# A change to a kernel

A Trainium2 kernel in raw Bass. Each change is traced through the code before it is run; then its result is given, and at the end why.

## The inputs

From the reference program:

~~~python
kernel_name = 'mk_decoder_postln_d1_seqx_r8_2cd312'
~~~

The reference program's inputs, by name, type and shape:

~~~text
x: float32 [16, 256, 128]
ctx_768: float32 [16, 64, 96]
mask_BxS_bk0: bool [16, 256]
L0_attn_Wq: float32 [128, 128]
L0_attn_bq: float32 [128]
L0_attn_Wk: float32 [128, 128]
L0_attn_bk: float32 [128]
L0_attn_Wv: float32 [128, 128]
L0_attn_bv: float32 [128]
L0_attn_gamma: float32 [128]
L0_attn_beta: float32 [128]
L0_xattn_Wq: float32 [128, 128]
L0_xattn_Wkv: float32 [256, 96]
L0_ffn_ln1_w: float32 [2, 128]
L0_ffn_ln1_b: float32 [2, 128]
L0_ffn_ln2_w: float32 [2, 128]
L0_ffn_ln2_b: float32 [2, 128]
L0_ffn_wq: float32 [2, 128, 128]
L0_ffn_wk: float32 [2, 128, 128]
L0_ffn_wv: float32 [2, 128, 128]
L0_ffn_wo: float32 [2, 128, 128]
L0_ffn_bq: float32 [2, 128]
L0_ffn_bk: float32 [2, 128]
L0_ffn_bv: float32 [2, 128]
L0_ffn_bo: float32 [2, 128]
L0_ffn_gate_w: float32 [2, 128, 8]
L0_ffn_gate_b: float32 [2, 8]
L0_ffn_e_w1: float32 [2, 8, 128, 512]
L0_ffn_e_b1: float32 [2, 8, 512]
L0_ffn_e_w2: float32 [2, 8, 512, 128]
L0_ffn_e_b2: float32 [2, 8, 128]
~~~

## The kernel

This version passes the check below. Parts that the changes do not touch are left out, as marked.

~~~python
from contextlib import ExitStack
import numpy as np
import concourse.bass as bass
from concourse import mybir
ALU = mybir.AluOpType
ACT = mybir.ActivationFunctionType
AX = mybir.AxisListType
F32 = mybir.dt.float32
F32R = mybir.dt.float32r
BF16 = mybir.dt.bfloat16
U8 = mybir.dt.uint8
U32 = mybir.dt.uint32
P = 128
B = 16
T = 256
NT = T // P
C = 128
H = 16
# ... lines 19 to 22 left out
E = 8
FF = 512
FC = FF // P
K2 = 2
# ... lines 27 to 29 left out
MROW = S4 * HROWS
MREND = MROW + 8
PASSES = B // 2
# ... lines 33 to 35 left out
LANES = 3
RING = 12
# ... lines 38 to 58 left out
        self.outputs = self.attend + self.n + PV_LAG
# ... lines 60 to 62 left out
class Signal:
    def __init__(self, sem, units, per=1):
        self.sem, self.before, total = sem, [], 0
        for unit in units:
            self.before.append(total)
            total += per if isinstance(per, int) else per.get(unit.kind, 0)
    def at(self, g, n=1):
        return self.before[g] + n
class LaneSignal:
    def __init__(self, sems, units, per):
        self.sems, self.value, totals = sems, [], [0] * len(sems)
        for g, unit in enumerate(units):
            totals[g % len(sems)] += 16 * (per if isinstance(per, int) else per.get(unit.kind, 0))
            self.value.append(totals[g % len(sems)])
    def sem(self, g):
        return self.sems[g % len(self.sems)]
    def at(self, g):
        return self.value[g]
class Bank:
    def __init__(self, tensor):
        self.tensor, self.sem, self.value = tensor, None, 0
# ... lines 84 to 87 left out
        self.sem, self.value = sem, value
class LoopSignal:
    def __init__(self, sem, lane):
        self.sem, self.lane, self.base, self.per = sem, lane, 0, 0
    def begin(self, per):
        self.base += PASSES * self.per
        self.per = per
    def at(self, n):
        return self.lane.p * self.per + (self.base + n)
class Lane:
# ... lines 98 to 101 left out
        self.loaded = self.counted("loaded")
        self.tok_ready = self.counted("tok_ready")
        self.transposed = self.counted("transposed")
        self.src_ready = self.counted("src_ready")
        self.split_ready = self.counted("split_ready")
        self.res_ready = self.counted("res_ready")
        self.res_stored = self.counted("res_stored")
        self.ln_var = self.counted("ln_var")
        self.ln_rstd = self.counted("ln_rstd")
        self.dve_step = self.counted("dve_step")
        self.gate_ready = self.counted("gate_ready")
        self.gate_diff = self.counted("gate_diff")
        self.gate_w = self.counted("gate_w")
        self.hidden_ready = self.counted("hidden_ready")
        self.gelu_done = self.counted("gelu_done")
        self.expert_y = self.counted("expert_y")
        self.acc_done = self.counted("acc_done")
        self.expert_chosen = self.counted("expert_chosen")
        self.expert_loaded = self.counted("expert_loaded")
        self.gate_row = self.counted("gate_row")
        self.sums_ready = self.counted("sums_ready")
        self.gate_bcast = self.counted("gate_bcast")
        self.dve_steps = 0
    def counted(self, name):
        signal = LoopSignal(self.ctx.enter_context(self.nc.semaphore(f"{self.name}_{name}")), self)
        self.sig[name] = signal
        return signal
    def begin_phase(self, per):
        for s, signal in self.sig.items():
            signal.begin(per.get(s, 0))
    def sb(self, name, shape, dtype=F32):
        return self.ctx.enter_context(self.nc.sbuf_tensor(f"{self.name}_{name}", shape, dtype))
def interleave(stages):
    waiting, live = sorted(stages, key=lambda stage: stage[0]), []
    slot = waiting[0][0]
    while waiting or live:
        while waiting and waiting[0][0] <= slot:
            live.append(waiting.pop(0))
        live.sort(key=lambda stage: stage[1])
        for stage in list(live):
            try:
                next(stage[2])
            except StopIteration:
                live.remove(stage)
        slot += 1
def rest(slots):
    for _ in range(slots):
        yield
def decoder(nc, ins, out):
    top = ExitStack()
    with top:
        def semaphore(name):
            return top.enter_context(nc.semaphore(name))
        def const(name, shape, dtype=F32):
            return top.enter_context(nc.sbuf_tensor(name, shape, dtype))
        sem_setup_dma, sem_late_dma = semaphore("setup_loaded"), semaphore("late_weights_loaded")
        sem_w1_hi, sem_setup, sem_setup_pool = (semaphore(n) for n in ("w1_hi_ready", "setup_step", "setup_pool_step"))
        lanes = [Lane(n, top, nc) for n in ("even", "odd")]
        held_dve, held_pool, held_sp = (semaphore(f"held_{e}") for e in ("dve", "pool", "sp"))
        banks = [top.enter_context(nc.psum_tensor(n, [P, 512], F32))
                 for n in ("scores0", "scores1", "scores2", "weights0", "weights1", "values", "tokens", "mixed")]
        score_banks, weight_banks, OB, tokens, mixed = banks[0:3], banks[3:5], banks[5], banks[6], banks[7]
        for L, own in zip(lanes, (banks[0:4], banks[4:8])):
            L.R, L.OB, L.M = own[0:2], own[2], own[3]
        scratch_x2 = [nc.dram_tensor(f"scratch_x2_{n}", [PASSES, P, NT, C], F32).ap() for n in range(2)]
        scratch_a = [nc.dram_tensor(f"scratch_a_{n}", [PASSES, P, NT, C], F32).ap() for n in range(2)]
# ... lines 168 to 170 left out
        def token_major(dram, lane, p):
            pairs = dram.rearrange("(p l) (n t) c -> l p t n c", l=2, t=P)
            return pairs[lane][bass.ds(p, 1)].rearrange("o t n c -> t (o n) c")
        def scratch(drams, lane, p):
            return drams[lane][bass.ds(p, 1)].rearrange("o t n c -> t (o n) c")
        ident = const("ident", [P, P])
        ones2 = const("ones2", [P, P], F32R)
        minus_half = const("minus_half", [P, NT])
# ... lines 179 to 186 left out
        K = [const(f"keys{n}", [P, H, T], F32R) for n in range(LANES)]
# ... lines 188 to 190 left out
        probs = const("probs", [P, RING, 512])
        W = const("parts", [P, 4, 2 * T], F32R)
        QK = const("queries_keys_taken", [P, 2 * T])
        srcT = [const(f"srcT{n}", [P, T]) for n in range(LANES)]
        keeprows = [const(f"keeprows{n}", [P, T], F32R) for n in range(2)]
        xin = [const(f"xin{n}", [P, NT, C]) for n in range(LANES)]
        resid = [const(f"resid{n}", [P, NT, C]) for n in range(LANES)]
        tok = [const(f"tok{n}", [P, NT, C]) for n in range(2)]
# ... lines 199 to 202 left out
        AO = [const(f"ao{n}", [P, NT, C]) for n in range(2)]
        res = [const(f"res{n}", [P, NT, C]) for n in range(2)]
# ... lines 205 to 210 left out
        norms = {n: [const(f"{what}_{n}", [P, NT] + more) for what, more in
                     (("stats", [6]), ("meanvar", [2]), ("vareps", []), ("rstd", []))] for n in ("pre", "post", "last")}
        for n, L in enumerate(lanes):
# ... lines 214 to 220 left out
            L.logits = L.sb("logits", [P, NT, E])
            L.top = L.sb("top", [P, NT, E])
            L.index = L.sb("index", [P, NT, E], U32)
            L.indexf = L.sb("indexf", [P, NT, E])
            L.diff = L.sb("diff", [P, NT])
            L.tanh = L.sb("tanh", [P, NT])
            L.gate2 = L.sb("gate2", [P, NT, K2])
            L.picked = L.sb("picked", [P, NT, K2, E])
            L.cw = L.sb("cw", [P, NT, E])
            L.hsum = L.sb("hsum", [P, 1])
# ... lines 231 to 241 left out
        for k in range(2):
            early.append((ctxT[:, :, k, :], ins["ctxT"].rearrange("b c k -> c b k")))
        early.append((pad8[:], ins["pad"].rearrange("b t n -> t b n")))
        rows = ins["rows"].shape[1]
        row_parts = const("row_parts", [P, rows], F32R)
        flat = probs[0:1].rearrange("p r n -> p (r n)")
        loaded_rows, low_rows = flat[:, 0:rows], flat[:, rows:2 * rows].bitcast(F32R)
        early.append((loaded_rows, ins["rows"]))
        place = 0
        for n, width in BIAS_ROWS:
            w[n + "_parts"] = row_parts[:, place:place + width]
            place += width
        w["m0_w1"] = const("m0_w1", [P, E, FF])
        w["m0_w2"] = const("m0_w2", [P, E, FC, C])
        w["m0_b1"] = const("m0_b1", [P, E, FC])
        w["m0_gw"] = const("m0_gw", [P, E])
        w["m0_gb"] = const("m0_gb", [P, E])
        late += [(w["m0_w1"][:, e, :], ins["m0_w1"][e]) for e in range(E)]
        late += [(w["m0_w2"][:, e], ins["m0_w2"][e]) for e in range(E)]
        late += [(w["m0_b1"][:], ins["m0_b1"]), (w["m0_gw"][:], ins["m0_gw"]),
                 (w["m0_gb"][:], ins["m0_gb"].to_broadcast([P, E]))]
        for n in ("l1_wq", "l1_wk", "l1_wv", "l1_wo"):
            w[n] = const(n, [P, C])
        for n in ("m0_lnw", "m0_lnb", "l1_bq", "l1_bk", "l1_ln1_w", "l1_ln1_b", "m1_lnw", "m1_lnb"):
            w[n] = const(n, [P, 1])
        w["m1_gw"] = const("m1_gw", [P, E])
# ... lines 268 to 273 stand in the diff
            L.g = flat[:, n * 2 * FC * T:(n + 1) * 2 * FC * T].rearrange("p (e c t) -> p e c t", e=2, c=FC)
        spare = [w[n][:].rearrange(p) for n, p in (("m0_w1", "p e f -> p (e f)"), ("m0_w2", "p e c n -> p (e c n)"))]
        for L, flat in zip(lanes, spare):
            L.w1 = flat[:, 0:K2 * FF].rearrange("p (e f) -> p e f", e=K2)
            L.w2 = flat[:, K2 * FF:2 * K2 * FF].rearrange("p (e c n) -> p e c n", e=K2, c=FC)
            flat = flat[:, 2 * K2 * FF:]
            L.b1 = flat[:, 0:K2 * FC].rearrange("p (e c) -> p e c", e=K2)
            L.b2 = flat[:, K2 * FC:K2 * FC + K2 * C].rearrange("p (e n) -> p e n", e=K2)
        def ones_against_maxima(dve, n, heads=S4):
            for a in range(heads):
                i = dve.tensor_scalar(K[n][MROW:MREND, 4 * a:4 * a + 4, :],
                                      max_rows[MROW:MREND, 0:1, None].to_broadcast([MREND - MROW, S4, T]),
                                      max_rows[MROW:MREND, 1 + a:2 + a], None, ALU.mult)
            return i
        setup_ctx = ExitStack()
        with setup_ctx, nc.Block() as block:
            hide_image = setup_ctx.enter_context(nc.sbuf_tensor("hide_image", [P, P], F32))
            max_row_part = setup_ctx.enter_context(nc.sbuf_tensor("max_row_part", [P, S4, 2], F32))
# ... lines 292 to 296 left out
            def _(pool):
# ... lines 298 to 300 left out
                pool.memset(ident[:], 0.0).then_inc(sem_setup_pool, 1)
# ... lines 302 to 306 left out
                pool.affine_select(out=max_row_part[:], in_=max_row_part[:], compare_op=ALU.not_equal, fill=1.0,
                                   base=-MROW, pattern=[[-1, S4], [-S4, 2]],
# ... lines 309 to 321 left out
            def _(dve):
# ... lines 323 to 326 left out
                for L in lanes:
                    dve.sem_inc(L.res_stored.sem, 16)
# ... lines 329 to 331 left out
                dve.tensor_reduce(max_rows[:, 1:1 + S4], max_row_part[:], AX.X, ALU.add).then_inc(sem_setup, 1)
                dve.wait_ge(sem_setup, 1)
        for L in lanes:
            L.res_stored.base = 16
        with nc.Block() as block:
# ... lines 337 to 342 left out
            def _(dve):
# ... lines 344 to 352 left out
                dve.tensor_tensor(low_rows, loaded_rows, row_parts[0:1, :].bitcast(F32),
                                  ALU.subtract).then_inc(sem_setup, 1)
                dve.wait_ge(sem_setup, 3)
        def link(L, dve, instruction, apart=False):
            L.dve_steps += 1
            instruction.then_inc(L.dve_step.sem, 1)
            if apart:
                dve.wait_ge(L.dve_step.sem, L.dve_step.at(L.dve_steps))
                dve.sem_inc(held_dve, 1)
            else:
                dve.wait_ge(L.dve_step.sem, L.dve_step.at(L.dve_steps))
        def dve_layer_norm(L, dve, z, n, normed, weight=None, offset=None, ready=None, eps=1e-5):
# ... lines 365 to 370 left out
            dve.tensor_scalar(L.vareps[:], L.meanvar[:, :, 1], eps, None, ALU.add).then_inc(L.ln_var.sem, 1)
# ... lines 372 to 378 left out
            dve.wait_ge(L.ln_rstd.sem, L.ln_rstd.at(n + 1))
# ... lines 380 to 388 left out
            else:
                i.then_inc(ready.sem, 1)
        def pool_layer_norm(L, pool, n):
            yield
            pool.wait_ge(L.ln_var.sem, L.ln_var.at(n + 1))
            pool.tensor_tensor(L.rstd[:], L.vareps[:], minus_half[:], ALU.pow).then_inc(L.ln_rstd.sem, 1)
            yield
        def pause(now, then):
            for _ in range(then - now):
                yield
        def idle(L, eng):
            yield
        def run(eng, stages, per=None, last_apart=False):
            even, odd = lanes
            def stage(L, n, p, last=False):
                L.p, L.last = p, last
                if n == 0:
                    L.dve_steps = 0
                return stages[n](L, eng)
            def turn(p, first=False, last=False):
                for n in range(len(stages)):
# ... lines 410 to 412 left out
                    else:
                        both = [stage(even, n, p, last), stage(odd, late, p if n else p - 1, last and n > 0)]
# ... lines 415 to 434 left out
        for n in range(2):
            of = lambda name: w[f"l{n}_{name}"]
# ... lines 437 to 439 left out
        for g, U in enumerate(units):
            at = first_slot[g - 1] + units[g - 1].n + (3 if units[g - 1].kind == "ctx" else 0) if g % (3 * B) else 0
            if g % (3 * B):
                last = units[g - 1]
# ... lines 444 to 449 left out
        def signal(name, per=1):
            return Signal(semaphore(name), units, per)
        def transfers(name, lanes_of, per):
            return LaneSignal([semaphore(f"{name}{n}") for n in range(lanes_of)], units, per)
        fetched, resid_loaded, stored = transfers("fetched", LANES, 1), transfers("resid_loaded", LANES, 1), transfers("stored", 2, 1)
        windows_stored, stacked = transfers("windows_stored", 2, S4), transfers("stacked", LANES, S4 + 1)
        maxrows_placed = transfers("maxrows_placed", LANES, S4)
        tok_ready, transposed, src_ready = signal("tok_ready"), signal("transposed"), signal("src_ready")
# ... lines 458 to 466 left out
        aoT_ready, aoT_taken, y_ready = (signal(n, {"ffn": 1}) for n in ("aoT_ready", "aoT_taken", "y_ready"))
        res_ready = signal("res_ready")
# ... lines 469 to 472 left out
        dve_step = semaphore("dve_step")
        dve_steps = [0]
# ... lines 475 to 480 left out
        def step(instruction):
            dve_steps[0] += 1
            instruction.then_inc(dve_step, 1)
        def settle(dve):
            dve.wait_ge(dve_step, dve_steps[0])
# ... lines 486 to 500 left out
        def sp_fetch(sp, g):
            src, by = source(g)
            if g >= LANES:
                sp.wait_ge(tok_ready.sem, tok_ready.at(g - LANES))
            if by is not None:
                sp.wait_ge(stored.sem(by), stored.at(by))
            sp.dma_start(xin[g % LANES][:], src).then_inc(fetched.sem(g), 16)
            yield
# ... lines 509 to 544 left out
        def sp_store(sp, g):
            sp.wait_ge(res_ready.sem, res_ready.at(g))
            sp.dma_start(target(g), res[g % 2][:]).then_inc(stored.sem(g), 16)
            yield
# ... lines 549 to 556 left out
        def pe_transpose(pe, g):
            X, U = tokens, units[g]
# ... lines 559 to 621 left out
        def pe_maxima(pe, g):
            X = mixed
# ... lines 624 to 692 left out
        def pe_outputs(pe, g):
            X, U = mixed, units[g]
# ... lines 695 to 722 left out
        def act_source(act, g):
            X, U = tokens, units[g]
# ... lines 725 to 735 left out
        def act_project(act, g):
            X, U = tokens, units[g]
# ... lines 738 to 804 left out
        def norm_begin(dve, which, g, z, eps, weight=None):
# ... lines 806 to 978 left out
                norm_end(dve, "last", g, normed, to).then_inc(res_ready.sem, 1)
# ... lines 980 to 1015 left out
        def pool_last(pool, g):
            yield from pool_norm(pool, "last", g)
# ... lines 1018 to 1026 left out
            def emit(eng, stages, more=()):
                interleave([(first_slot[g] + at, rank, stage(eng, g)) for g in items for at, rank, stage in stages(g)] + list(more))
# ... lines 1029 to 1049 left out
        moe_per = dict(loaded=16, tok_ready=1, transposed=1, src_ready=1, res_ready=1, res_stored=16, gate_ready=1)
        def pe_experts(L, pe, n, w1_hi, w1_lo, w2, b2rows):
            hT_hi, hT_lo = L.HI[:, 0:T], L.LO[:, 0:T]
            pe.wait_ge(L.split_ready.sem, L.split_ready.at(1))
            def outputs(e):
                pe.wait_ge(L.gelu_done.sem, L.gelu_done.at(2 * (e + 1)))
                if e >= 2:
                    pe.wait_ge(L.acc_done.sem, L.acc_done.at(e - 1))
                y = (L.OB, L.M)[e % 2]
                for t in range(NT):
                    for c in range(FC):
                        i = pe.matmul(y[:, t * C:(t + 1) * C], L.g[:, e % 2, c, t * P:(t + 1) * P], w2(e, c),
                                      start=(c == 0), stop=False)
                    i = pe.matmul(y[:, t * C:(t + 1) * C], ones2[:], b2rows(e), start=False, stop=True)
                i.then_inc(L.expert_y.sem, 1)
            for e in range(n):
                for half in range(2):
                    if e >= 1:
                        pe.wait_ge(L.gelu_done.sem, L.gelu_done.at(2 * e - 1 + half))
                    for k in range(2):
                        to, c = L.R[half][:, k * T:(k + 1) * T], 2 * half + k
# ... lines 1071 to 1073 left out
                    i.then_inc(L.hidden_ready.sem, 1)
# ... lines 1075 to 1079 left out
        def act_experts(L, act, n, b1):
            for e in range(n):
                if e >= 2:
                    act.wait_ge(L.expert_y.sem, L.expert_y.at(e - 1))
                for half in range(2):
                    act.wait_ge(L.hidden_ready.sem, L.hidden_ready.at(2 * e + half + 1))
                    for k in range(2):
                        c = 2 * half + k
                        i = act.activation(L.g[:, e % 2, c, :], L.R[half][:, k * T:(k + 1) * T], ACT.Gelu,
                                           bias=b1(e, c))
                    i.then_inc(L.gelu_done.sem, 1)
                yield
            yield
        def token_experts():
            w1, w2, b1, b2rows = (w[n] for n in ("m0_w1", "m0_w2", "m0_b1", "m0_b2_parts"))
            gw, gb, lnw, lnb = (w[n] for n in ("m0_gw", "m0_gb", "m0_lnw", "m0_lnb"))
            w1_hi, w1_lo = (K[n][:].rearrange("p h k -> p (h k)").rearrange("p (e f) -> p e f", e=E) for n in range(2))
            with nc.Block() as block:
                @block.scalar
                def _(act):
                    for e in range(E):
                        act.copy(w1_hi[:, e], w1[:, e]).then_inc(sem_w1_hi, 1)
# ... lines 1102 to 1108 left out
            per = moe_per | dict(split_ready=1, ln_var=1, ln_rstd=1, gate_diff=1, gate_w=1, hidden_ready=2 * E,
                                 gelu_done=2 * E, expert_y=E, acc_done=E, dve_step=10)
            for L in lanes:
                L.begin_phase(per)
            def dve_gate(L, dve):
                yield
                yield
                dve.wait_ge(L.loaded.sem, L.loaded.at(16))
# ... lines 1117 to 1119 left out
                dve.wait_ge(L.src_ready.sem, L.src_ready.at(1))
                link(L, dve, dve.tensor_copy(L.HI[:, 0:T], L.hT[:]))
                dve.tensor_tensor(L.LO[:, 0:T], L.hT[:], L.HI[:, 0:T].bitcast(F32),
                                  ALU.subtract).then_inc(L.split_ready.sem, 1)
                yield
                dve.wait_ge(L.gate_ready.sem, L.gate_ready.at(1))
# ... lines 1126 to 1130 left out
                dve.tensor_tensor(L.diff[:], L.top[:, :, 0], L.top[:, :, 1], ALU.subtract).then_inc(L.gate_diff.sem, 1)
# ... lines 1132 to 1137 left out
                dve.wait_ge(L.gate_w.sem, L.gate_w.at(1))
# ... lines 1139 to 1147 left out
            def weigh(L, dve, e):
                yield
                dve.wait_ge(L.expert_y.sem, L.expert_y.at(e + 1))
# ... lines 1151 to 1155 left out
                i.then_inc(L.acc_done.sem, 1)
                dve.wait_ge(L.acc_done.sem, L.acc_done.at(e + 1))
            def dve_experts(L, dve):
                dve.wait_ge(L.res_stored.sem, L.res_stored.at(0))
                for e in range(E):
                    yield from weigh(L, dve, e)
                dve.tensor_copy(L.diff[:], L.tanh[:]).then_inc(L.res_ready.sem, 1)
                yield
            def pe_gate(L, pe):
                for _ in range(4):
                    yield
                pe.wait_ge(L.tok_ready.sem, L.tok_ready.at(1))
                for t in range(NT):
                    i = pe.transpose(L.M[:, t * P:(t + 1) * P], L.tok[:, t, :], ident[:])
                i.then_inc(L.transposed.sem, 1)
                yield
                yield
                pe.wait_ge(L.src_ready.sem, L.src_ready.at(1))
                for t in range(NT):
                    i = pe.matmul(L.OB[:, t * E:(t + 1) * E], L.hT[:, t * P:(t + 1) * P], gw[:], start=True, stop=True)
                i.then_inc(L.gate_ready.sem, 1)
                yield
                yield
                yield
            def act_gate(L, act):
                for _ in range(5):
                    yield
                act.wait_ge(L.transposed.sem, L.transposed.at(1))
                act.activation(L.hT[:], L.M[:, 0:T], ACT.Identity, bias=lnb[:], scale=lnw[:]).then_inc(L.src_ready.sem, 1)
                yield
                yield
                yield
                act.wait_ge(L.gate_diff.sem, L.gate_diff.at(1))
                act.activation(L.tanh[:], L.diff[:], ACT.Tanh, scale=0.5).then_inc(L.gate_w.sem, 1)
                yield
# ... lines 1191 to 1196 left out
            def sp_load(L, sp, p):
                sp.dma_start(L.x[:], scratch(scratch_a, lanes.index(L), p)).then_inc(L.loaded.sem, 16)
            def sp_store(L, sp):
                if not L.last:
                    sp.wait_ge(L.acc_done.sem, L.acc_done.at(1))
                    sp.sem_inc(held_sp, 1)
                    sp_load(L, sp, L.p + 1)
                for _ in range(3):
                    yield
                sp.wait_ge(L.res_ready.sem, L.res_ready.at(1))
                sp.sem_inc(held_sp, 1)
                sp.dma_start(scratch(scratch_b, lanes.index(L), L.p), L.res[:]).then_inc(L.res_stored.sem, 16)
                yield
            def pool_gate(L, pool):
                yield
                yield
                yield from pool_layer_norm(L, pool, 0)
            with nc.Block() as block:
                @block.sync
                def _(sp):
# ... lines 1217 to 1219 left out
                    for L in lanes:
                        sp.wait_ge(L.res_stored.sem, L.res_stored.at(16))
                @block.tensor
                def _(pe):
                    run(pe, [pe_gate, pe_token_experts])
                @block.scalar
                def _(act):
                    run(act, [act_gate, act_token_experts])
                @block.vector
                def _(dve):
                    run(dve, [dve_gate, dve_experts], per)
                @block.gpsimd
                def _(pool):
                    run(pool, [pool_gate, idle])
        token_experts()
        with nc.Block() as block:
            @block.vector
            def _(dve):
                for n in range(2):
                    dve.memset(K[n][:].bitcast(F32), 0.0).then_inc(sem_setup, 1)
                dve.wait_ge(sem_setup, 6)
                for n in range(2):
                    i = ones_against_maxima(dve, n)
                i.then_inc(sem_setup, 1)
                dve.wait_ge(sem_setup, 7)
# ... lines 1245 to 1407 stand in the diff
def _layout(i):
    d = {"x": i["x"], "ctxT": i["ctx_768"].transpose(0, 2, 1),
         "pad": i["mask_BxS_bk0"].reshape(B, NT, P).transpose(0, 2, 1)}
    d["a_wq"], d["a_wk"], d["a_wv"] = _by_lane(i["L0_attn_Wq"]), _by_lane(i["L0_attn_Wk"]), i["L0_attn_Wv"]
    d["a_bq"] = _by_lane(i["L0_attn_bq"]).reshape(C, 1)
    d["a_bk"] = _by_lane(i["L0_attn_bk"]).reshape(1, C)
    d["a_bv"] = i["L0_attn_bv"].reshape(1, C)
    d["a_gamma"] = i["L0_attn_gamma"].reshape(1, C)
    d["a_beta"] = i["L0_attn_beta"].reshape(1, C)
    d["x_wq"] = _by_lane(i["L0_xattn_Wq"].T)
    d["x_wk"] = _by_lane(i["L0_xattn_Wkv"][:C].T)
    d["x_wv"] = i["L0_xattn_Wkv"][C:].T
    for n in range(2):
        f = lambda k: i["L0_ffn_" + k][n]
        d[f"l{n}_wq"], d[f"l{n}_wk"] = _by_lane(f("wq")), _by_lane(f("wk"))
        d[f"l{n}_wv"], d[f"l{n}_wo"] = f("wv"), f("wo")
        d[f"l{n}_bq"], d[f"l{n}_bk"] = _by_lane(f("bq")).reshape(C, 1), _by_lane(f("bk")).reshape(C, 1)
# ... lines 1425 to 1427 left out
        d[f"m{n}_gw"], d[f"m{n}_gb"] = f("gate_w"), f("gate_b").reshape(1, E)
        d[f"m{n}_w1"] = f("e_w1")
        d[f"m{n}_w2"] = f("e_w2").reshape(E, FC, P, C).transpose(0, 2, 1, 3)
        b1 = f("e_b1").reshape(E, FC, P)
        d[f"m{n}_b1"] = b1.transpose(2, 0, 1) if n == 0 else b1.transpose(0, 2, 1)
# ... lines 1433 to 1437 left out
def kernel(**inputs):
# ... lines 1439 to 1442 left out
    ins = {k: nc.dram_tensor(f"in_{k}", a.shape, mybir.dt.from_np(a.dtype), kind="ExternalInput").ap()
# ... lines 1444 to 1448 left out
~~~

## The check

Each version is built for the chip and then run in the instruction-level simulator with its race detector on. The run must end, and the outputs must be finite and agree with the reference within bounds. A version can fail by a data race, a semaphore race, a deadlock, NaN or inf, wrong values, a read of memory that it has not written, or a refusal by the build. The simulator fills memory that was never written with NaN and refuses most reads of bytes that still belong to an earlier tile.

## Change 1, to the kernel above

~~~diff
--- before.py
+++ after.py
@@ -268,6 +268,14 @@
         w["m1_gb"] = const("m1_gb", [1, E])
         late += [(w[n][:], ins[n]) for n in list(w) if n[:2] in ("l1", "m1") and n[-6:] != "_parts" or n[:5] == "m0_ln"]
         number = const("number", [P, E])
+        logits_rows, top_rows = ([const(f"{n}_row{k}", [1, E]) for k in range(LANES)] for n in ("logits", "top"))
+        index_rows = [const(f"index_row{k}", [1, E], U32) for k in range(LANES)]
+        diff, tanh = ([const(f"{n}_row{k}", [1, 1]) for k in range(2)] for n in ("diff", "tanh"))
+        halves = [const(f"halves{k}", [1, K2]) for k in range(2)]
+        cw2 = [const(f"cw2_{k}", [P, K2]) for k in range(LANES)]
+        hsum = [const(f"hsum{k}", [P, 1]) for k in range(2)]
+        base_sum = [const(f"base{k}", [P, NT, C]) for k in range(2)]
+        pool_step = semaphore("pool_step")
         ones_row = const("ones_row", [1, P])
         flat = probs[:].rearrange("p r n -> p (r n)")
         for n, L in enumerate(lanes):
@@ -1245,163 +1253,255 @@
         attention(range(3 * B, 4 * B))
         def sequence_experts():
             gw, gb, lnw, lnb = (w[n] for n in ("m1_gw", "m1_gb", "m1_lnw", "m1_lnb"))
-            for L in lanes:
-                L.logits, L.top, L.index = L.logits[0:1, 0], L.top[0:1, 0], L.index[0:1, 0]
-                L.diff, L.tanh, L.gate2 = L.diff[0:1, 0:1], L.tanh[0:1, 0:1], L.gate2[0:1, 0]
-                L.cw = L.cw[:, 0, 0:K2]
-            per = moe_per | dict(loaded=32, ln_var=2, ln_rstd=2, gate_diff=1, gate_w=1, gate_row=1,
-                                 gate_bcast=1, sums_ready=1, hidden_ready=2 * K2, gelu_done=2 * K2, expert_y=K2,
-                                 acc_done=K2, expert_chosen=1, expert_loaded=16 * 4 * K2, dve_step=11)
-            for L in lanes:
-                L.begin_phase(per)
-            def dve_gate(L, dve):
-                dve.wait_ge(L.loaded.sem, L.loaded.at(32))
-                dve.wait_ge(L.res_ready.sem, L.res_ready.at(0))
-                dve.tensor_tensor(L.sum[:], L.x[:], L.x2[:], ALU.add).then_inc(L.sums_ready.sem, 1)
-                yield from dve_layer_norm(L, dve, L.x, 0, L.tok, ready=L.tok_ready)
-                yield from pause(2, 3)
-                dve.wait_ge(L.gate_ready.sem, L.gate_ready.at(1))
-                link(L, dve, dve.scalar_tensor_tensor(L.logits, L.OB[0:1, 0:E], 1.0 / T, gb[:], ALU.mult, ALU.add), apart=True)
-                link(L, dve, dve.max(L.top, L.logits))
-                dve.tensor_tensor(L.diff, L.top[:, 0:1], L.top[:, 1:2], ALU.subtract).then_inc(L.gate_diff.sem, 1)
-                dve.max_index(L.index, L.top, L.logits).then_inc(L.expert_chosen.sem, 1)
-                yield from pause(3, 5)
-                dve.wait_ge(L.gate_w.sem, L.gate_w.at(1))
-                dve.tensor_scalar(L.gate2[:, 0:1], L.tanh, 0.5, 0.5, ALU.mult, ALU.add)
-                dve.tensor_scalar(L.gate2[:, 1:2], L.tanh, -0.5, 0.5, ALU.mult, ALU.add).then_inc(L.gate_row.sem, 1)
-                yield
-                dve.wait_ge(L.gate_bcast.sem, L.gate_bcast.at(1))
-                link(L, dve, dve.tensor_copy(L.cw, L.OB[:, 0:K2]))
-                yield
-            def dve_experts(L, dve):
-                yield from pause(0, 3)
+            hidden_banks, y_banks, tokens, gate_bank = banks[0:3], banks[3:5], banks[5], banks[6]
+            one = [None] * B
+            def signal(name, per=1):
+                return Signal(semaphore("expert_" + name), one, per)
+            def transfers(name, lanes_of, per):
+                return LaneSignal([semaphore(f"expert_{name}{n}") for n in range(lanes_of)], one, per)
+            fetched, base_loaded, weights_loaded = transfers("fetched", LANES, 1), transfers("base_loaded", LANES, 2), transfers("weights_loaded", LANES, 4 * K2)
+            stored = transfers("stored", 2, 1)
+            tok_ready, transposed, src_ready, logits_ready = (signal(n) for n in ("tok_ready", "transposed", "src_ready", "logits_ready"))
+            diff_ready, chosen, halves_ready, weights_ready, spread_ready, cw_ready = (
+                signal(n) for n in ("diff_ready", "chosen", "halves_ready", "weights_ready", "spread_ready", "cw_ready"))
+            hidden_ready, gelu_done, y_ready = (signal(n, 2 * K2) for n in ("hidden_ready", "gelu_done", "y_ready"))
+            base_ready, y_taken, res_ready = signal("base_ready"), signal("y_taken", K2), signal("res_ready")
+            first_var, first_rstd, last_var, last_rstd = (signal(n) for n in ("first_var", "first_rstd", "last_var", "last_rstd"))
+            flat = probs[:].rearrange("p r n -> p (r n)")
+            g_of = [flat[:, n * 2 * FC * T:(n + 1) * 2 * FC * T].rearrange("p (e c t) -> p e c t", e=2, c=FC) for n in range(LANES)]
+            hidden_w, out_w, out_b = [], [], []
+            both = [w[n][:].rearrange(p) for n, p in (("m0_w1", "p e f -> p (e f)"), ("m0_w2", "p e c n -> p (e c n)"))]
+            for n in range(LANES):
+                room = both[0][:, n * K2 * FF:(n + 1) * K2 * FF]
+                hidden_w.append(room.rearrange("p (e f) -> p e f", e=K2))
+                room = both[1][:, n * K2 * FF:(n + 1) * K2 * FF]
+                out_w.append(room.rearrange("p (e c n) -> p e c n", e=K2, c=FC))
+                room = both[0][:, 3 * K2 * FF + n * K2 * C:3 * K2 * FF + (n + 1) * K2 * C]
+                out_b.append(room.rearrange("p (e n) -> p e n", e=K2))
+            hidden_b = [both[1][:, 3 * K2 * FF + n * K2 * FC:3 * K2 * FF + (n + 1) * K2 * FC].rearrange("p (e c) -> p e c", e=K2)
+                        for n in range(LANES)]
+            x_kept, x2_kept, base = resid, [K[n][:, 0:1, :].bitcast(F32).rearrange("p h (n c) -> p (h n) c", n=NT) for n in range(LANES)], base_sum
+            logits, top, index = logits_rows, top_rows, index_rows
+            def sp_fetch(sp, q):
+                if q >= LANES:
+                    sp.wait_ge(tok_ready.sem, tok_ready.at(q - LANES))
+                sp.dma_start(xin[q % LANES][:], scratch_a[q % 2][q // 2]).then_inc(fetched.sem(q), 16)
+                yield
+            def sp_base(sp, q):
+                if q >= LANES:
+                    sp.wait_ge(base_ready.sem, base_ready.at(q - LANES))
+                sp.dma_start(x_kept[q % LANES][:], scratch_a[q % 2][q // 2]).then_inc(base_loaded.sem(q), 16)
+                sp.dma_start(x2_kept[q % LANES], scratch_x2[q % 2][q // 2]).then_inc(base_loaded.sem(q), 16)
+                yield
+            def sp_weights(sp, q):
+                lane = q % LANES
+                sp.wait_ge(chosen.sem, chosen.at(q))
+                if q >= LANES:
+                    sp.wait_ge(y_ready.sem, y_ready.at(q - LANES, 2 * K2))
+                    sp.wait_ge(base_ready.sem, base_ready.at(q - LANES))
+                for k in range(K2):
+                    e = sp.value_load(index[lane][0:1, k:k + 1], min_val=0, max_val=E - 1)
+                    of = lambda d, s: d[bass.ds(e, 1)].rearrange(s)
+                    sp.dma_start(hidden_w[lane][:, k, :], of(ins["m1_w1"], "o p f -> p (o f)")).then_inc(weights_loaded.sem(q), 16)
+                    sp.dma_start(out_w[lane][:, k], of(ins["m1_w2"], "o p c n -> p (o c) n")).then_inc(weights_loaded.sem(q), 16)
+                    sp.dma_start(hidden_b[lane][:, k], of(ins["m1_b1"], "o p c -> p (o c)")).then_inc(weights_loaded.sem(q), 16)
+                    sp.dma_start(out_b[lane][:, k], ins["m1_b2"][bass.ds(e, 1)].to_broadcast([P, C])).then_inc(weights_loaded.sem(q), 16)
+                yield
+            def sp_store(sp, q):
+                sp.wait_ge(res_ready.sem, res_ready.at(q))
+                sp.dma_start(out[q].rearrange("(n t) c -> t n c", t=P), res[q % 2][:]).then_inc(stored.sem(q), 16)
+                yield
+            def pe_gate(pe, q):
+                pe.wait_ge(tok_ready.sem, tok_ready.at(q))
+                if q:
+                    pe.wait_ge(src_ready.sem, src_ready.at(q - 1))
+                for t in range(NT):
+                    i = pe.transpose(tokens[:, t * P:(t + 1) * P], tok[q % 2][:, t, :], ident[:])
+                i.then_inc(transposed.sem, 1)
+                yield
+                pe.wait_ge(src_ready.sem, src_ready.at(q))
+                if q:
+                    pe.wait_ge(cw_ready.sem, cw_ready.at(q - 1))
+                pe.matmul(gate_bank[0:1, 0:E], hsum[q % 2][:], gw[:], start=True, stop=True).then_inc(logits_ready.sem, 1)
+                yield from rest(3)
+                pe.wait_ge(halves_ready.sem, halves_ready.at(q))
+                pe.matmul(gate_bank[:, 0:K2], ones_row[:], halves[q % 2][:], start=True, stop=True).then_inc(spread_ready.sem, 1)
+                yield
+            def pe_hidden(pe, q):
+                lane = q % LANES
+                pe.wait_ge(weights_loaded.sem(q), weights_loaded.at(q))
+                for r in range(2 * K2):
+                    n = hidden_ready.at(q, r)
+                    if n >= 3:
+                        pe.wait_ge(gelu_done.sem, n - 2)
+                    e, half = divmod(r, 2)
+                    for k in range(2):
+                        c = 2 * half + k
+                        i = pe.matmul(hidden_banks[n % 3][:, k * T:(k + 1) * T], hidden_w[lane][:, e, c * P:(c + 1) * P], srcT[lane][:],
+                                      start=True, stop=True)
+                    i.then_inc(hidden_ready.sem, 1)
+                    yield
+            def pe_out(pe, q):
+                lane = q % LANES
+                for r in range(2 * K2):
+                    e, t = divmod(r, 2)
+                    if t == 0:
+                        if q:
+                            pe.wait_ge(y_taken.sem, y_taken.at(q - 1, e + 1))
+                        pe.wait_ge(gelu_done.sem, gelu_done.at(q, 2 * e + 2))
+                    for c in range(FC):
+                        i = pe.matmul(y_banks[e][:, t * C:(t + 1) * C], g_of[lane][:, e, c, t * P:(t + 1) * P], out_w[lane][:, e, c, :],
+                                      start=(c == 0), stop=(c == FC - 1))
+                    i.then_inc(y_ready.sem, 1)
+                    yield
+            def act_gate(act, q):
+                act.wait_ge(transposed.sem, transposed.at(q))
+                if q >= LANES:
+                    act.wait_ge(hidden_ready.sem, hidden_ready.at(q - LANES, 2 * K2))
+                if q >= 2:
+                    act.wait_ge(logits_ready.sem, logits_ready.at(q - 2))
+                act.activation(srcT[q % LANES][:], tokens[:, 0:T], ACT.Identity, bias=lnb[:], scale=lnw[:],
+                               accum_out=hsum[q % 2][:]).then_inc(src_ready.sem, 1)
+                yield from rest(2)
+                act.wait_ge(diff_ready.sem, diff_ready.at(q))
+                act.activation(tanh[q % 2][:], diff[q % 2][:], ACT.Tanh, scale=0.5).then_inc(weights_ready.sem, 1)
+                yield
+            def act_hidden(act, q):
+                lane = q % LANES
+                if q >= LANES:
+                    act.wait_ge(y_ready.sem, y_ready.at(q - LANES, 2 * K2))
+                for r in range(2 * K2):
+                    n = hidden_ready.at(q, r)
+                    e, half = divmod(r, 2)
+                    act.wait_ge(hidden_ready.sem, n + 1)
+                    for k in range(2):
+                        c = 2 * half + k
+                        i = act.activation(g_of[lane][:, e, c, :], hidden_banks[n % 3][:, k * T:(k + 1) * T], ACT.Gelu,
+                                           bias=hidden_b[lane][:, e, c:c + 1])
+                    i.then_inc(gelu_done.sem, 1)
+                    yield
+            def norm_stats(dve, which, z):
+                stats, meanvar, vareps, rstd = norms[which]
+                for t in range(NT):
+                    i = dve.bn_stats(stats[:, t, :], z[:, t, :])
+                step(i)
+            def norm_var_of(dve, which, since, done):
+                stats, meanvar, vareps, rstd = norms[which]
+                dve.wait_ge(dve_step, since)
+                for t in range(NT):
+                    i = dve.bn_aggr(meanvar[:, t, :], stats[:, t, :])
+                step(i)
+                settle(dve)
+                dve.tensor_scalar(vareps[:], meanvar[:, :, 1], 1e-5, None, ALU.add).then_inc(done.sem, 1)
+            def norm_apply(dve, which, z, to):
+                stats, meanvar, vareps, rstd = norms[which]
+                for t in range(NT):
+                    i = dve.tensor_scalar(to[:, t, :], z[:, t, :], meanvar[:, t, 0:1], rstd[:, t:t + 1],
+                                          ALU.subtract, ALU.mult)
+                return i
+            def dve_gate(dve, q):
+                lane, two = q % LANES, q % 2
+                dve.wait_ge(fetched.sem(q), fetched.at(q))
+                norm_stats(dve, "pre", xin[lane])
+                since = dve_steps[0]
+                yield
+                norm_var_of(dve, "pre", since, first_var)
+                yield
+                dve.wait_ge(first_rstd.sem, first_rstd.at(q))
+                if q >= 2:
+                    dve.wait_ge(transposed.sem, transposed.at(q - 2))
+                norm_apply(dve, "pre", xin[lane], tok[two]).then_inc(tok_ready.sem, 1)
+                yield from rest(2)
+                dve.wait_ge(logits_ready.sem, logits_ready.at(q))
+                if q >= LANES:
+                    dve.wait_ge(weights_loaded.sem(q - LANES), weights_loaded.at(q - LANES))
+                if q >= 2:
+                    dve.wait_ge(weights_ready.sem, weights_ready.at(q - 2))
+                step(dve.scalar_tensor_tensor(logits[lane][:], gate_bank[0:1, 0:E], 1.0 / T, gb[:], ALU.mult, ALU.add))
+                settle(dve)
+                step(dve.max(top[lane][:], logits[lane][:]))
+                settle(dve)
+                dve.tensor_tensor(diff[two][:], top[lane][:, 0:1], top[lane][:, 1:2], ALU.subtract).then_inc(diff_ready.sem, 1)
+                dve.max_index(index[lane][:], top[lane][:], logits[lane][:]).then_inc(chosen.sem, 1)
+                yield from rest(2)
+                dve.wait_ge(weights_ready.sem, weights_ready.at(q))
+                if q >= 2:
+                    dve.wait_ge(spread_ready.sem, spread_ready.at(q - 2))
+                dve.tensor_scalar(halves[two][:, 0:1], tanh[two][:], 0.5, 0.5, ALU.mult, ALU.add)
+                dve.tensor_scalar(halves[two][:, 1:2], tanh[two][:], -0.5, 0.5, ALU.mult, ALU.add).then_inc(halves_ready.sem, 1)
+                yield
+                dve.wait_ge(spread_ready.sem, spread_ready.at(q))
+                if q >= LANES:
+                    dve.wait_ge(y_taken.sem, y_taken.at(q - LANES, K2))
+                    dve.wait_ge(base_ready.sem, base_ready.at(q - LANES))
+                dve.tensor_copy(cw2[lane][:], gate_bank[:, 0:K2]).then_inc(cw_ready.sem, 1)
+                yield
+            def dve_out(dve, q):
+                lane, two = q % LANES, q % 2
+                total = base[two][:].rearrange("p t c -> p (t c)")
+                dve.wait_ge(base_ready.sem, base_ready.at(q))
+                dve.wait_ge(cw_ready.sem, cw_ready.at(q))
                 for e in range(K2):
-                    yield
-                    dve.wait_ge(L.expert_y.sem, L.expert_y.at(e + 1))
-                    y = (L.M, L.R[1])[e]
-                    dve.wait_ge(L.expert_loaded.sem, L.expert_loaded.at(16 * 4 * K2))
-                    link(L, dve, dve.tensor_tensor(L.y[:], y[:, 0:NT * C].rearrange("p (t c) -> p t c", t=NT),
-                                                   L.b2[:, e, None, :].to_broadcast([P, NT, C]), ALU.add))
-                    link(L, dve, dve.scalar_tensor_tensor(L.sum[:].rearrange("p t c -> p (t c)"),
-                                                          L.y[:].rearrange("p t c -> p (t c)"), L.cw[:, e:e + 1],
-                                                          L.sum[:].rearrange("p t c -> p (t c)"), ALU.mult, ALU.add))
-                yield
-                dve.wait_ge(L.res_stored.sem, L.res_stored.at(0))
-                yield from dve_layer_norm(L, dve, L.sum, 1, L.res, ready=L.res_ready)
-                yield
-            def pe_gate(L, pe):
-                yield from pause(0, 2)
-                pe.wait_ge(L.tok_ready.sem, L.tok_ready.at(1))
-                for t in range(NT):
-                    i = pe.transpose(L.M[:, t * P:(t + 1) * P], L.tok[:, t, :], ident[:])
-                i.then_inc(L.transposed.sem, 1)
-                yield from pause(2, 3)
-                pe.wait_ge(L.src_ready.sem, L.src_ready.at(1))
-                pe.matmul(L.OB[0:1, 0:E], L.hsum[:], gw[:], start=True, stop=True).then_inc(L.gate_ready.sem, 1)
-                yield from pause(3, 6)
-                pe.wait_ge(L.gate_row.sem, L.gate_row.at(1))
-                pe.matmul(L.OB[:, 0:K2], ones_row[:], L.gate2, start=True, stop=True).then_inc(L.gate_bcast.sem, 1)
-                yield
-            def pe_two_experts(L, pe):
-                yield
-                pe.wait_ge(L.expert_loaded.sem, L.expert_loaded.at(16 * 4 * K2))
-                def outputs(e):
-                    pe.wait_ge(L.gelu_done.sem, L.gelu_done.at(2 * (e + 1)))
-                    y = (L.M, L.R[1])[e]
-                    for t in range(NT):
-                        for c in range(FC):
-                            i = pe.matmul(y[:, t * C:(t + 1) * C], L.g[:, e, c, t * P:(t + 1) * P], L.w2[:, e, c, :],
-                                          start=(c == 0), stop=(c == FC - 1))
-                    i.then_inc(L.expert_y.sem, 1)
+                    dve.wait_ge(y_ready.sem, y_ready.at(q, 2 * e + 2))
+                    i = dve.scalar_tensor_tensor(total, y_banks[e][:, 0:NT * C], cw2[lane][:, e:e + 1], total, ALU.mult, ALU.add)
+                    i.then_inc(y_taken.sem, 1)
+                    yield from rest(2 - e)
+                    dve.wait_ge(y_taken.sem, y_taken.at(q, e + 1))
+                norm_stats(dve, "last", base[two])
+                since = dve_steps[0]
+                yield
+                norm_var_of(dve, "last", since, last_var)
+                yield
+                dve.wait_ge(last_rstd.sem, last_rstd.at(q))
+                if q >= 2:
+                    dve.wait_ge(stored.sem(q - 2), stored.at(q - 2))
+                norm_apply(dve, "last", base[two], res[two]).then_inc(res_ready.sem, 1)
+                yield
+            def pool_rstd(pool, which, var, rstd_of, q):
+                stats, meanvar, vareps, rstd = norms[which]
+                pool.wait_ge(var.sem, var.at(q))
+                pool.tensor_tensor(rstd[:], vareps[:], minus_half[:], ALU.pow).then_inc(rstd_of.sem, 1)
+            def pool_first(pool, q):
+                pool_rstd(pool, "pre", first_var, first_rstd, q)
+                yield
+            def pool_last(pool, q):
+                pool_rstd(pool, "last", last_var, last_rstd, q)
+                yield
+            def pool_base(pool, q):
+                lane, two = q % LANES, q % 2
+                pool.wait_ge(base_loaded.sem(q), base_loaded.at(q))
+                pool.wait_ge(weights_loaded.sem(q), weights_loaded.at(q))
+                pool.wait_ge(cw_ready.sem, cw_ready.at(q))
+                if q >= 2:
+                    pool.wait_ge(res_ready.sem, res_ready.at(q - 2))
+                pool.tensor_tensor(base[two][:], x_kept[lane][:], x2_kept[lane], ALU.add).then_inc(pool_step, 1)
                 for e in range(K2):
-                    for half in range(2):
-                        if e >= 1:
-                            pe.wait_ge(L.gelu_done.sem, L.gelu_done.at(2 * e - 1 + half))
-                        for k in range(2):
-                            c = 2 * half + k
-                            i = pe.matmul(L.R[half][:, k * T:(k + 1) * T], L.w1[:, e, c * P:(c + 1) * P], L.hT[:],
-                                          start=True, stop=True)
-                        i.then_inc(L.hidden_ready.sem, 1)
-                    yield from pause(2 * e + 1, 3 + e)
-                outputs(0)
-                yield
-                outputs(1)
-                yield
-            def act_gate(L, act):
-                yield from pause(0, 2)
-                act.wait_ge(L.transposed.sem, L.transposed.at(1))
-                act.activation(L.hT[:], L.M[:, 0:T], ACT.Identity, bias=lnb[:], scale=lnw[:],
-                               accum_out=L.hsum[:]).then_inc(L.src_ready.sem, 1)
-                yield from pause(2, 4)
-                act.wait_ge(L.gate_diff.sem, L.gate_diff.at(1))
-                act.activation(L.tanh, L.diff, ACT.Tanh, scale=0.5).then_inc(L.gate_w.sem, 1)
-                yield
-            def act_two_experts(L, act):
-                yield
+                    pool.tensor_scalar(out_b[lane][:, e], out_b[lane][:, e], cw2[lane][:, e:e + 1], None, ALU.mult).then_inc(pool_step, 1)
                 for e in range(K2):
-                    for half in range(2):
-                        act.wait_ge(L.hidden_ready.sem, L.hidden_ready.at(2 * e + half + 1))
-                        for k in range(2):
-                            c = 2 * half + k
-                            i = act.activation(L.g[:, e, c, :], L.R[half][:, k * T:(k + 1) * T], ACT.Gelu,
-                                               bias=L.b1[:, e, c:c + 1])
-                        i.then_inc(L.gelu_done.sem, 1)
-                    yield
-                    yield
-            def sp_load(L, sp, p):
-                lane = lanes.index(L)
-                sp.dma_start(L.x[:], scratch(scratch_a, lane, p)).then_inc(L.loaded.sem, 16)
-                sp.dma_start(L.x2[:], scratch(scratch_x2, lane, p)).then_inc(L.loaded.sem, 16)
-            def sp_gate(L, sp):
-                yield from pause(0, 4)
-                sp.wait_ge(L.expert_chosen.sem, L.expert_chosen.at(1))
-                sp.sem_inc(held_sp, 1)
-                for k in range(K2):
-                    e = sp.value_load(L.index[0:1, k:k + 1], min_val=0, max_val=E - 1)
-                    one = lambda d, s: d[bass.ds(e, 1)].rearrange(s)
-                    sp.dma_start(L.w1[:, k, :], one(ins["m1_w1"], "o p f -> p (o f)")).then_inc(L.expert_loaded.sem, 16)
-                    sp.dma_start(L.w2[:, k], one(ins["m1_w2"], "o p c n -> p (o c) n")).then_inc(L.expert_loaded.sem, 16)
-                    sp.dma_start(L.b1[:, k], one(ins["m1_b1"], "o p c -> p (o c)")).then_inc(L.expert_loaded.sem, 16)
-                    sp.dma_start(L.b2[:, k], ins["m1_b2"][bass.ds(e, 1)].to_broadcast([P, C])).then_inc(
-                        L.expert_loaded.sem, 16)
-                yield
-            def sp_store(L, sp):
-                if not L.last:
-                    sp.wait_ge(L.tok_ready.sem, L.tok_ready.at(1))
-                    sp.sem_inc(held_sp, 1)
-                    sp.wait_ge(L.sums_ready.sem, L.sums_ready.at(1))
-                    sp.sem_inc(held_sp, 1)
-                    sp_load(L, sp, L.p + 1)
-                yield from pause(0, 8)
-                sp.wait_ge(L.res_ready.sem, L.res_ready.at(1))
-                sp.sem_inc(held_sp, 1)
-                sp.dma_start(token_major(out, lanes.index(L), L.p), L.res[:]).then_inc(L.res_stored.sem, 16)
-                yield
-            def pool_gate(L, pool):
-                yield from pool_layer_norm(L, pool, 0)
-            def pool_last_norm(L, pool):
-                yield from pause(0, 6)
-                yield from pool_layer_norm(L, pool, 1)
+                    pool.wait_ge(pool_step, 4 * q + 3 + e)
+                    i = pool.tensor_tensor(base[two][:], base[two][:], out_b[lane][:, e, None, :].to_broadcast([P, NT, C]), ALU.add)
+                    i.then_inc(*((pool_step, 1) if e == 0 else (base_ready.sem, 1)))
+                yield
+            def emit(eng, *stages):
+                interleave([(4 * q + at, rank, stage(eng, q)) for q in range(B) for at, rank, stage in stages])
             with nc.Block() as block:
                 @block.sync
                 def _(sp):
-                    for L in lanes:
-                        sp_load(L, sp, 0)
-                    run(sp, [sp_gate, sp_store], last_apart=True)
-                    for L in lanes:
-                        sp.wait_ge(L.res_stored.sem, L.res_stored.at(16))
+                    emit(sp, (-14, 1, sp_fetch), (-5, 0, sp_weights), (-1, 1, sp_base), (12, 2, sp_store))
+                    for q in range(B - 2, B):
+                        sp.wait_ge(stored.sem(q), stored.at(q))
                 @block.tensor
                 def _(pe):
-                    run(pe, [pe_gate, pe_two_experts])
+                    emit(pe, (0, 0, pe_hidden), (3, 1, pe_out), (-8, 2, pe_gate))
                 @block.scalar
                 def _(act):
-                    run(act, [act_gate, act_two_experts])
+                    emit(act, (0, 0, act_hidden), (-8, 1, act_gate))
                 @block.vector
                 def _(dve):
-                    run(dve, [dve_gate, dve_experts], per)
+                    emit(dve, (4, 0, dve_out), (-12, 1, dve_gate))
                 @block.gpsimd
                 def _(pool):
-                    run(pool, [pool_gate, pool_last_norm])
+                    emit(pool, (-11, 0, pool_first), (8, 0, pool_last), (2, 1, pool_base))
         sequence_experts()
 def _by_lane(a):
     return a.reshape(a.shape[:-1] + (S4, S4, DH)).swapaxes(-3, -2).swapaxes(-2, -1).reshape(a.shape)
~~~

### Trace

1. Hunks in order.
 - Hunk 1 adds `logits_rows`, `top_rows`, `index_rows` (3 each), `diff`, `tanh`, `halves` (2 each), `cw2` (3), `hsum` (2), `base_sum` (2 of [P,2,128]) and semaphore `pool_step`.
 - Hunk 2, setup: `begin_phase` and the `L.*` views go. In come `Signal`/`LaneSignal` objects over 16 items, hidden banks 0-2, y banks 3-4, `tokens` bank 5 and gate bank 6. Views cut three lanes out of `m0_w1`, `m0_w2`, `probs` and `K`.
 - Hunk 2, SP: `sp_fetch`, `sp_base`, `sp_weights`, `sp_store`.
 - Hunk 2, PE: `pe_gate`, `pe_hidden`, `pe_out`. ACT: `act_gate`, `act_hidden`.
 - Hunk 2, DVE: norm helpers, `dve_gate`, `dve_out`. Pool: two rstd stages and `pool_base`.
 - Hunk 2, `emit`: static interleave at slot 4q+at, replacing `run`.

2. Space and extents. The new constants hold 9·32 + 4·4 + 2·8 + 3·8 + 2·4 + 2·1024 = 2400 bytes per partition before padding. The whole total cannot be formed, because many allocations are left out. The views can be measured:
 - `g_of` uses 3·2048 = 6144 = 12·512 elements of `probs`, an exact fit.
 - `hidden_w` takes 0..3072 of 4096 and `out_b` 3072..3840. `out_w` takes 0..3072 and `hidden_b` 3072..3096. No overlap.
 - `x2_kept` is `K[n][:, 0:1, :]`, 256 elements seen as [P,2,128], with mergeable strides. `K` has `LANES` = 3 tensors.

3. Names. `top` becomes a local in `sequence_experts`; does that break `semaphore`? `semaphore` is defined in `decoder` and closes over the outer `top` ExitStack, so it does not. `step`, `settle` and `dve_steps` are in the decoder scope, and the count continues from attention.

4. Slots. SP: fetch 4q-14, weights 4q-5, base 4q-1, store 4q+12. DVE: stats 4q-12, var 4q-11, apply 4q-10, logits 4q-8, halves 4q-6, cw 4q-5; out 4q+4 and 4q+6, stats +7, var +8, apply +9. PE: transpose 4q-8, logits 4q-7, spread 4q-4, hidden 4q+r, out 4q+3+r. ACT: source 4q-8, tanh 4q-6, gelu 4q+r. Pool: first 4q-11, base 4q+2, last 4q+8.

5. Is there a cycle? DVE logits (4q-8) waits for PE at 4q-7, and cw (4q-5) for spread at 4q-4, so DVE can depend on PE one slot later. PE waits on DVE are at least two slots back: `tok_ready` 4q-10 for 4q-8, `cw_ready(q-1)` 4q-9 for 4q-7, `halves_ready` 4q-6 for 4q-4, `y_taken(q-1,1)` 4q for 4q+3. Shifting DVE by 1.5 makes every such edge point backwards.
 With ACT at +0.2, tanh (-5.8) follows diff (-6.5), and halves (-4.5) follows tanh. With Pool at +1.6, base (4q+3.6) follows `res_ready(q-2)` (4q+2.5), and DVE out (4q+5.5) follows base. SP weights 4q-5 follows `y_ready(q-3,4)` at 4q-6, chosen at -6.5 and `base_ready(q-3)` at -8.4. Store +12 follows +10.5. No cycle remains.

6. First, middle and last trips of `pool_step`. Each item adds 1 + 2 + 1 = 4. Item 0: 1, 3 after the scalings, wait 3, add, 4, wait 4. Item 7 waits 31 and 32; item 15 waits 63 and 64. Each wait names the complete count. Here the elementwise Pool instructions of `pool_base` keep partitions on their own cores, and the waits cover the chain. `base_ready` is on the last add.

7. Lane semaphores. `weights_loaded` gains 8·16 = 128 per item; lane 0 ends at 768 for q=15. Could item q+3 fill item q's count? `sp_weights` first waits `y_ready.at(q - LANES, 2 * K2)`, which comes after PE waited for those weights. Base loads (32) wait `base_ready(q-3)`, fetches wait `tok_ready(q-3)`, and store q follows a DVE wait on `stored(q-2)`. The Trainium skill's warning about two in-flight DMA groups sharing one semaphore is met.

8. PSUM banks.
 - Hidden item n uses bank n%3. For n=3 PE waits `gelu_done` ≥ 1, so item 0 has been read; for n=63 it waits 61, covering item 60.
 - y bank e: PE waits `y_taken.at(q - 1, e + 1)`, and DVE waits `2 * e + 2`, which is both halves. The second half's `start` clears bits after the first group has closed, and data stay, as the Trainium skill's PSUM page states.
 - Gate bank: logits write waits `cw_ready(q-1)`; spread waits `halves_ready(q)`, later on DVE than its logits read.
 - Tokens: transpose waits `src_ready(q-1)`, ACT waits `transposed(q)`. No two engines meet in a bank.

9. Two-deep buffers. `tok` waits `transposed(q-2)`, `hsum` waits `logits_ready(q-2)`, `diff` waits `weights_ready(q-2)`, `halves` waits `spread_ready(q-2)`, `res` waits `stored(q-2)`, `base` waits `res_ready(q-2)`. `tanh` has no direct wait: can ACT overwrite it at q while DVE still reads q-2? ACT waits `diff_ready(q)`. DVE slot 4q-8 comes after halves(q-2) at 4q-14, and `spread_ready(q-2)` was waited at 4q-13, itself behind `halves_ready(q-2)`. Closed.

10. Three-deep buffers.
 - `srcT`: ACT waits `hidden_ready(q-3,4)`. PE hidden reads after its own `src_ready(q)` wait at 4q-7.
 - `g_of`: ACT waits `y_ready(q-3,4)`.
 - - `index`: DVE waits `weights_loaded(q-3)`, whose last DMAs follow both `value_load`s.
 - `cw2`: waits `y_taken(q-3,2)` for DVE's reads and `base_ready(q-3)` for Pool's.
 - `out_b`, scaled in place by Pool: the reload waits `base_ready(q-3)`.
 - `hidden_b`: ACT reads after `hidden_ready`, behind PE's `weights_loaded` wait.
 - `resid` and `K`: the reload waits `base_ready(q-3)`.

11. DVE read after write. The skill warns that DRAIN alone does not protect it. Stats is followed by a wait on `since`, aggregate by `settle`, logits and max by `settle`. The `y_taken` wait stands between the two accumulations and before the last stats. `vareps` is rewritten only after the rstd wait of the previous item. `rstd` is rewritten by Pool only after the next var, whose settle follows the previous apply.

12. Arithmetic. Old: x + x2 + Σ cw(y + b2). New: Pool forms x + x2 + Σ cw·b2, and DVE adds Σ cw·y. Same value. Scratch index `[q % 2][q // 2]` matches batch = 2p + lane, and `out[q]` with `(n t) c -> t n c` matches `token_major`.

13. Legality. Pool touches SBUF only. DVE accumulates one PSUM and one SBUF tensor, with an SBUF scalar. Unrolling raises `value_load` calls to 32; how the builder hands out registers is not shown, and the Trainium skill does not say. The end of attention is left out; the old phase also read its scratch results at once.

14. Weighing. No printed line gives a fault. The riskiest new access is Pool's in-place scaling of `out_b`, beside the next DMA into it; it closes with `sp.wait_ge(base_ready.sem, base_ready.at(q - LANES))`. Residual doubt lies in SBUF room and register or semaphore supply, none of which can be totalled. The forecast is a pass.

Verdict before the run: it passes the check (chance of passing: 82 in 100).

### Result

The version passed the check. It also gave the right result on a Trainium2 chip.

## Why change 1 passed

A near version failed with a data race:

~~~text
PsumBankConflict: PSUM bank conflict (core 0): DVE READ(weights0) and the earlier PE WRITE(weights0) both use PSUM bank 3, partitions 0-31, and nothing orders them: the earlier instruction is PE instruction #8620 and engine DVE is only synchronized with PE instructions through #8606.
Prior Instruction I-21360 :  PE Matmult out=[dt.float32@weights0_set+384:[[512, 128], [1, 128]]] in=[dt.float32@m0_w2_set+768:[[4096, 128], [1, 128]], dt.float32@probs_set+1664:[[6144, 128], [1, 128]]] start_tensor_calc=False stop_tensor_calc=False tile_size=(128, 128) tile_position=(0, 0) 
[cut]
~~~

From that version to this one:

~~~diff
--- before.py
+++ after.py
@@ -1266,5 +1266,5 @@
                 signal(n) for n in ("diff_ready", "chosen", "halves_ready", "weights_ready", "spread_ready", "cw_ready"))
             hidden_ready, gelu_done, y_ready = (signal(n, 2 * K2) for n in ("hidden_ready", "gelu_done", "y_ready"))
-            base_ready, y_taken, res_ready = signal("base_ready"), signal("y_taken"), signal("res_ready")
+            base_ready, y_taken, res_ready = signal("base_ready"), signal("y_taken", K2), signal("res_ready")
             first_var, first_rstd, last_var, last_rstd = (signal(n) for n in ("first_var", "first_rstd", "last_var", "last_rstd"))
             flat = probs[:].rearrange("p r n -> p (r n)")
@@ -1343,13 +1343,13 @@
                     yield
             def pe_out(pe, q):
-                lane, y = q % LANES, y_banks[q % 2]
-                if q >= 2:
-                    pe.wait_ge(y_taken.sem, y_taken.at(q - 2))
+                lane = q % LANES
                 for r in range(2 * K2):
                     e, t = divmod(r, 2)
                     if t == 0:
+                        if q:
+                            pe.wait_ge(y_taken.sem, y_taken.at(q - 1, e + 1))
                         pe.wait_ge(gelu_done.sem, gelu_done.at(q, 2 * e + 2))
                     for c in range(FC):
-                        i = pe.matmul(y[:, (e * NT + t) * C:(e * NT + t + 1) * C], g_of[lane][:, e, c, t * P:(t + 1) * P], out_w[lane][:, e, c, :],
+                        i = pe.matmul(y_banks[e][:, t * C:(t + 1) * C], g_of[lane][:, e, c, t * P:(t + 1) * P], out_w[lane][:, e, c, :],
                                       start=(c == 0), stop=(c == FC - 1))
                     i.then_inc(y_ready.sem, 1)
@@ -1433,10 +1433,10 @@
                 dve.wait_ge(spread_ready.sem, spread_ready.at(q))
                 if q >= LANES:
-                    dve.wait_ge(y_taken.sem, y_taken.at(q - LANES))
+                    dve.wait_ge(y_taken.sem, y_taken.at(q - LANES, K2))
                     dve.wait_ge(base_ready.sem, base_ready.at(q - LANES))
                 dve.tensor_copy(cw2[lane][:], gate_bank[:, 0:K2]).then_inc(cw_ready.sem, 1)
                 yield
             def dve_out(dve, q):
-                lane, two, y = q % LANES, q % 2, y_banks[q % 2]
+                lane, two = q % LANES, q % 2
                 total = base[two][:].rearrange("p t c -> p (t c)")
                 dve.wait_ge(base_ready.sem, base_ready.at(q))
@@ -1444,13 +1444,8 @@
                 for e in range(K2):
                     dve.wait_ge(y_ready.sem, y_ready.at(q, 2 * e + 2))
-                    i = dve.scalar_tensor_tensor(total, y[:, e * NT * C:(e + 1) * NT * C], cw2[lane][:, e:e + 1], total, ALU.mult, ALU.add)
-                    if e == 0:
-                        step(i)
-                        first = dve_steps[0]
-                        yield from rest(2)
-                        dve.wait_ge(dve_step, first)
-                i.then_inc(y_taken.sem, 1)
-                yield
-                dve.wait_ge(y_taken.sem, y_taken.at(q))
+                    i = dve.scalar_tensor_tensor(total, y_banks[e][:, 0:NT * C], cw2[lane][:, e:e + 1], total, ALU.mult, ALU.add)
+                    i.then_inc(y_taken.sem, 1)
+                    yield from rest(2 - e)
+                    dve.wait_ge(y_taken.sem, y_taken.at(q, e + 1))
                 norm_stats(dve, "last", base[two])
                 since = dve_steps[0]
~~~

The easiest place to break is the hand-over of expert outputs from PE to DVE. DVE waits `y_ready.at(q, 2 * e + 2)`, so it reads expert 0 while PE may already be writing expert 1. This version sends expert 1 to another bank with `y_banks[e][:, t * C:(t + 1) * C]`. PE returns to bank e only after `y_taken.at(q - 1, e + 1)`, which is count 2(q-1)+e+1 now that `y_taken` gives K2 = 2 per item.

The near version used `y_banks[q % 2]` for both experts, with columns `(e * NT + t) * C`. The message names a PE write at `weights0_set+384`, which is e=1, t=1, in bank 3. It also names an unordered DVE read of that bank, with DVE synchronized only through #8606 while the write is #8620. That read is likely the expert 0 accumulation; its columns are not printed.

The deciding rule is in the Trainium skill's PSUM page and matches the message: two engines must not touch one bank and quadrant at once, even at disjoint columns. The near version's wait for q-2 guarded reuse between items, not the two experts inside one item.

Elsewhere the `pool_step` waits name complete totals, and weight reloads wait for both `y_ready` and `base_ready` of q-3.

The trace in hindsight. The forecast was right. Step 8 decided it: it paired bank e with `y_taken.at(q - 1, e + 1)` and with a DVE wait for both token halves, and closed with no two engines in a bank. Recounting confirms 2400 bytes, 6144 elements of `probs`, lane 0 ending at 768, waits 31 and 32 for item 7 and 63 and 64 for item 15, and the slot offsets. Step 13's register doubt and step 14's doubts about SBUF room and semaphore supply are settled by the pass. The end of attention stays unprinted, and the chip result comes from its own run. Step 14 ranked the `out_b` reload as riskiest, while the near failure shows the y banks were the tighter place.

To carry over. When a pipelined rewrite lets one engine read a finished part of a PSUM output while TensorE writes the next part, check that the parts lie in different banks, since disjoint columns of one bank and quadrant still conflict. Then check that the return wait counts each part.
